# A change to a kernel

A Trainium2 kernel in raw Bass. Each change is traced through the code before it is run; then its result is given, and at the end why.

## The inputs

From the reference program:

~~~python
kernel_name = 'mk_lm_tower_d1_tok_ids256_r4_24edc1'
~~~

The reference program's inputs, by name, type and shape:

~~~text
x: int32 [64, 128]
fside_BS_t: float32 [64, 128]
L0_tok_weight: float32 [64, 256]
L0_attn_Wq: float32 [64, 512]
L0_attn_Wk: float32 [64, 512]
L0_attn_Wv: float32 [64, 512]
L0_attn_Wo: float32 [512, 64]
L0_ffn_router_w1: float32 [64, 32]
L0_ffn_router_b1: float32 [32]
L0_ffn_router_w2: float32 [32, 6]
L0_ffn_router_b2: float32 [6]
L0_ffn_expert_w1: float32 [6, 64, 64]
L0_ffn_expert_b1: float32 [6, 64]
L0_ffn_expert_w2: float32 [6, 64, 64]
L0_ffn_expert_b2: float32 [6, 64]
L0_ffn_expert_w3: float32 [6, 64, 64]
L0_ffn_expert_b3: float32 [6, 64]
~~~

## The kernel

This version passes the check below. Parts that the changes do not touch are left out, as marked.

~~~python
from contextlib import ExitStack
import concourse.bass as bass
from concourse import mybir
F32 = mybir.dt.float32
F32R = mybir.dt.float32r
BF16 = mybir.dt.bfloat16
I32 = mybir.dt.int32
ALU = mybir.AluOpType
ACT = mybir.ActivationFunctionType
AX = mybir.AxisListType
P = 128
D = 64
HEADS = 8
NV = 256
VK = NV // P
NB = 64
S = 128
E = 6
PAIRS = E // 2
EPS = 1e-5
SCALE = float(D) ** 0.5
CG = 8
NG = NV // CG
FB = 16
NF = D // FB
# ... lines 26 to 34 left out
HEAD_ORDER = (0, 2, 4, 6, 1, 3, 5, 7)
T_BANKS = (2, 3, 4, 0)
TB = 8
# ... lines 38 to 54 stand in the diff
        def sb(name, shape, dt=F32, where=ctx):
            return where.enter_context(nc.sbuf_tensor(name, shape, dt))
        PS = ctx.enter_context(nc.psum_tensor("PS", [P, 8, 512], F32))
        cst = sb("cst", [P, C_END])
        ident = cst[:, C_ID:C_ID + P]
        table = sb("table", [P, VK, D])
        xt_i = sb("xt_i", [P, NB], I32)
# ... lines 62 to 79 stand in the diff
        b3hi, b3lo = sb("b3hi", [D, D], F32R, att), sb("b3lo", [D, D], F32, att)
        b3t = sb("b3t", [D, 2, D], F32, att)
        selb2 = sb("selb2", [P, PAIRS, D], F32, att)
        lnt = sb("lnt", [P, 6, VK], F32, att)
        nT = sb("nT", [P, NV], F32, att)
        NDhi, NDlo = sb("NDhi", [P, NV], F32R, att), sb("NDlo", [P, NV], F32R, att)
        xt_f = sb("xt_f", [P, NB], F32, att)
        iota_b = sb("iota_b", [P, NV], BF16, att)
# ... lines 88 to 94 stand in the diff
        setup = ExitStack()
        xc0 = sb("xc0", [P, VK, D], F32, setup)
        sq0 = sb("sq0", [P, VK, D], F32, setup)
        nn0 = sb("nn0", [P, VK, 2, D], F32, setup)
# ... lines 99 to 106 left out
        TS = sb("TS", [P, NG, 2, CG, HEADS], F32R, setup)
        OHt = sb("OHt", [P, 2, OB, NV], BF16, setup)
        As = [sb(f"As{i}", [P, 4, NV], F32, setup) for i in range(2)]
# ... lines 110 to 133 stand in the diff
        WB = [sb(f"WB{i}", [P, PAIRS, TOK]) for i in range(RING)]
        GG = [sb(f"GG{i}", [D, HT]) for i in range(RING)]
        GP = sb("GP", [D, HT], F32R)
        H1 = [sb(f"H1{q}", [P, TOK]) for q in range(PAIRS)]
        H2g = [sb(f"H2g{q}", [P, TOK]) for q in range(PAIRS)]
        OT = sb("OT", [P, HT])
        Y = [sb(f"Y{i}", [P, TB, D]) for i in range(2)]
# ... lines 141 to 163 stand in the diff
        wb_ld = [sem(f"wb_ld{i}") for i in range(RING)]
        gg_ld = [sem(f"gg_ld{i}") for i in range(RING)]
        gg_zero, gp_hi, gp_ready = sem("gg_zero"), sem("gp_hi"), sem("gp_ready")
# ... lines 167 to 177 stand in the diff
            eng.wait_ge(gs_act, 2 * n + 2)
            eng.wait_ge(gs_dve, 2 * n + 2)
            if n == 0:
                eng.wait_ge(ah_dve, 4)
                eng.wait_ge(ah_pool, 4)
                eng.wait_ge(cnt_sb, 1)
                eng.wait_ge(vo_ready, 1)
            if half >= G2_RING and n % 2 == 0:
                eng.wait_ge(o_ps, 4 * ((half - G2_RING) // 2 + 1))
# ... lines 187 to 190 left out
        def unit_sent(eng, n):
            eng.wait_ge(sent_pool[n % GS_RING], 16 * POOL_DMAS * (n // GS_RING + 1))
# ... lines 193 to 196 left out
        def two_banks(b):
            return PS[:, b:b + 2, :].rearrange("p b n -> p (b n)")
        def l2_bank(q):
            return B_X if q == 2 else B_L2
# ... lines 201 to 211 left out
        def over(ap, n):
            return ap.unsqueeze(2).broadcast_to([ap.shape[0], ap.shape[1], n])
# ... lines 214 to 217 left out
        @block.sync
        def _(sp):
            sp.dma_start(table[:], tab.rearrange("(k p) d -> p k d", p=P)).then_inc(ld_tab, 16)
# ... lines 221 to 239 stand in the diff
            x_load(sp, 2)
            for i in range(STEPS + LAG):
                if i < STEPS:
                    if i + 3 < STEPS:
                        sp.wait_ge(oh_b, VK * (i + 2))
                        x_load(sp, i + 3)
                    sp.wait_ge(gt_sb, i + 1)
                    if i >= RING:
                        sp.wait_ge(wb_ld[i % RING], 32 * (i // RING))
                        sp.wait_ge(gg_ld[i % RING], 128 * (i // RING))
                    sp.dma_start(gate_dram[i % RING].rearrange("e (t k) -> t e k", k=S),
                                 GT[i % 2][:]).then_inc(gate_st[i % 2], 16)
                    sp.wait_ge(gate_st[i % 2], 16 * (i // 2 + 1))
                    if i >= RING:
                        sp.wait_ge(h2_sb, PAIRS * (i - RING + 1))
                        sp.wait_ge(gp_ready, i - RING + 1)
                    for e in range(2):
                        src = gate_dram[i % RING].rearrange("(q e) k -> e q k", e=2)[e:e + 1]
                        sp.dma_start(WB[i % RING][e * D:(e + 1) * D, :, :],
                                     src.broadcast_to([D, PAIRS, TOK])).then_inc(wb_ld[i % RING], 16)
                    if i == 0:
                        sp.wait_ge(gg_zero, RING)
                    for w in range(2):
                        for u in range(2):
                            for z in range(2):
# ... lines 265 to 267 left out
                                ).then_inc(gg_ld[i % RING], 16)
                if i >= LAG:
                    s = i - LAG
                    sp.wait_ge(y_sb, s + 1)
                    sp.dma_start(out[s * TB:(s + 1) * TB].rearrange("t p f -> p t f"),
                                 Y[s % 2][:]).then_inc(y_st[s % 2], 16)
            for i in range(2):
                sp.wait_ge(y_st[i], 16 * (STEPS // 2))
        @block.gpsimd
# ... lines 277 to 287 stand in the diff
            pool.wait_ge(const_ready, 2)
            pool.tensor_tensor(lnt[:, 3, :], lnt[:, 2, :], mhalf[:, 0:VK], ALU.pow).then_inc(ln0_pool, 1)
            for t in range(1, 8, 2):
                pool.wait_ge(ah_hi_act, t // 2 + 1)
                rows = slice(4 * t, 4 * t + 4)
                pool.tensor_tensor(AH[D:P, rows, :], As[t % 2][D:P], AH[D:P, rows, :].bitcast(F32),
                                   ALU.subtract).then_inc(ah_pool, 1)
            for n in range(UNITS):
                send_unit(pool, n, range(POOL_DMAS), sent_pool)
            pool.wait_ge(o_ps, NF * 4)
# ... lines 298 to 307 stand in the diff
                pool.wait_ge(r2_ok, i)
                pool.tensor_tensor(r1[:], h, upper(h), ALU.subtract).then_inc(r1_ok, 1)
                pool.wait_ge(r1_ok, i + 1)
# ... lines 311 to 323 stand in the diff
                if i + 1 < STEPS:
# ... lines 325 to 334 stand in the diff
                    cut(i + 3)
# ... lines 336 to 341 stand in the diff
            act.dma_start(b2_s[:], b2).then_inc(ld_b, 16)
            act.dma_start(b3_s[:], b3).then_inc(ld_b, 16)
            act.dma_start(W3s[:], w3.rearrange("(q p) o -> p q o", p=P)).then_inc(ld_w3, 16)
            act.wait_ge(wvo_ps, 1)
            for odd in range(2):
                act.activation(WVO[:, odd::2, :], PS[0:D, 5 + 2 * odd, 0:4 * D].rearrange("p (h o) -> p h o", o=D),
                               ACT.Copy).then_inc(wvo_sb, 1)
            act.wait_ge(nT_ps, 1)
            act.activation(nT[:], PS[:, 6, 0:NV], ACT.Copy).then_inc(nT_sb, 1)
# ... lines 351 to 354 left out
            for k in range(VK):
                act.wait_ge(vo_ps, k + 1)
                act.activation(VOs[:, k, :], PS[:, 6 + k, :], ACT.Copy).then_inc(vo_sb, 1)
# ... lines 358 to 376 left out
            def bd(n):
# ... lines 378 to 381 left out
                for c in range(BD_DVE, CG):
                    ins = act.activation(BD[n % BD_RING][:, :, :, c, :], vo_slice(n), ACT.Copy,
                                         scale=cst[:, C_MASK + c:C_MASK + c + 1])
                ins.then_inc(bd_act, 1)
            def o_evac(m):
# ... lines 387 to 389 left out
                act.activation(O1[m % 2][:], PS[:, B_O + m % 2, :], ACT.Copy).then_inc(o_sb, 1)
            bd(0)
            bd(1)
            for n in range(UNITS):
                if n >= GS_RING:
                    unit_sent(act, n - GS_RING)
                for j in (0, 2):
                    act.wait_ge(g_ps, 4 * n + j + 1)
                    act.activation(Gs[n % GS_RING][:, 2 * j:2 * j + 2, :].rearrange("p g a -> p (g a)"),
                                   PS[:, B_G + j, :], ACT.Copy).then_inc(gs_act, 1)
# ... lines 400 to 403 left out
            for m in range(4 * (NF - 1), 4 * NF):
                o_evac(m)
            def relu1(s, q):
# ... lines 407 to 413 stand in the diff
                    act.wait_ge(y_sb, i - H_RING + 1)
                act.activation(H2[i % H_RING][:].rearrange("p t f -> p (t f)"), PS[:, B_H, :], ACT.Copy)\
                   .then_inc(h_sb, 1)
            def gates_hi(s):
                act.wait_ge(gg_ld[s % RING], 128 * (s // RING + 1))
                if s >= 1:
                    act.wait_ge(l3_ps, s)
# ... lines 421 to 443 stand in the diff
                a, b, s, ahead = i < STEPS, i >= LAG, i - LAG, i + 1 < STEPS
                if ahead:
                    squares(i + 1)
# ... lines 447 to 458 stand in the diff
                if a:
                    act.wait_ge(rt_dve, RT * i + 3)
# ... lines 461 to 471 stand in the diff
                    take_h(i + 2)
                if ahead:
                    rows_out(i + 1)
                if b:
                    act.wait_ge(l3_ps, s + 1)
                    act.activation(OT[:], PS[:, B_Y, :], ACT.Copy).then_inc(ot_sb, 1)
                if a:
# ... lines 479 to 481 left out
                    act.activation(GT[i % 2][:], PS[0:TB * E, B_L2, 0:P], ACT.Copy).then_inc(gt_sb, 1)
        @block.tensor
        def _(pe):
            pe.wait_ge(ld_v, 16)
            pe.wait_ge(ld_o, 16)
            for h in HEAD_ORDER:
                rows = slice(D * (h % 2), D * (h % 2) + D)
# ... lines 489 to 523 left out
            for x, h in enumerate(HEAD_ORDER):
                rows = slice(D * (h % 2), D * (h % 2) + D)
# ... lines 526 to 604 left out
            def gather(i):
                pe.wait_ge(oh_b, VK * (i + 1))
                pe.wait_ge(r2_ok, i + 1)
                if i == 0:
                    pe.wait_ge(h_tab, NF * 4 * VK)
# ... lines 610 to 612 left out
                for t in range(TB):
                    for k in range(VK):
                        for x, part in enumerate(parts):
                            ins = pe.matmul(PS[:, B_H, t * D:(t + 1) * D], OH[i % 2][:, k, t * S:(t + 1) * S],
                                            part[:, k, t * D:(t + 1) * D], start=(k == 0 and x == 0),
# ... lines 618 to 651 stand in the diff
                pe.wait_ge(gate_ready, i + 1)
                if i >= 1:
                    pe.wait_ge(gt_sb, i)
                if i >= LAG:
                    pe.wait_ge(h2_sb, PAIRS * (i - LAG + 1))
                pe.transpose(PS[0:TB * E, B_L2, 0:P], gate[:].rearrange("p t e -> p (t e)"), ident)\
                  .then_inc(gt_ps, 1)
# ... lines 659 to 669 stand in the diff
                if s == 0 and q == 0:
                    pe.wait_ge(ld_w2, 32)
# ... lines 672 to 683 stand in the diff
                if q == 0:
                    if s >= 1:
                        pe.wait_ge(y_sb, s)
                    if s + LAG < STEPS:
                        pe.wait_ge(rt_dve, RT * (s + LAG) + 1)
# ... lines 689 to 691 left out
                if q == PAIRS - 1:
                    pe.wait_ge(gp_ready, s + 1)
                    ins = pe.matmul(PS[:, B_Y, :], BB[:].rearrange("p u o -> p (u o)"), GP[:], start=False, stop=True,
                                    skip_group_check=True)
# ... lines 696 to 705 left out
            for i in range(STEPS + LAG):
                a, b, s, ahead = i < STEPS, i >= LAG, i - LAG, i + 1 < STEPS
# ... lines 708 to 734 left out
        def _(dve):
            dve.wait_ge(ld_tab, 16)
            dve.tensor_reduce(lnt[:, 0, :], table[:], AX.X, ALU.add).then_inc(ln0, 1)
            dve.wait_ge(ln0, 1)
            dve.scalar_tensor_tensor(out=xc0[:], in0=lnt[:, 0, :].unsqueeze(2).broadcast_to([P, VK, D]),
                                     scalar=-1.0 / D, in1=table[:], op0=ALU.mult, op1=ALU.add).then_inc(ln0, 1)
            dve.wait_ge(ln0, 2)
            dve.tensor_tensor(sq0[:], xc0[:], xc0[:], ALU.mult).then_inc(ln0, 1)
            dve.wait_ge(ln0, 3)
            dve.tensor_reduce(lnt[:, 1, :], sq0[:], AX.X, ALU.add).then_inc(ln0, 1)
            dve.wait_ge(ld_c, 16)
            dve.wait_ge(ld_x, 16)
            dve.tensor_copy(iota_b[:], cst[:, C_ROW:C_ROW + NV]).then_inc(x_f, 1)
            dve.tensor_copy(xt_f[:], xt_i[:]).then_inc(x_f, 1)
            dve.wait_ge(x_f, 2)
            def one_hots(a):
                if a >= 2:
                    dve.wait_ge(cnt_ps, a - 1)
                for b in range(OB):
                    ins = dve.tensor_scalar(OHt[:, a % 2, b, :], iota_b[:], xt_f[:, OB * a + b:OB * a + b + 1],
                                            None, ALU.is_equal)
# ... lines 756 to 761 stand in the diff
                                  ALU.mult).then_inc(ln0, 1)
            dve.wait_ge(nT_sb, 1)
            dve.tensor_copy(NDhi[:], nT[:]).then_inc(nd_hi, 1)
            dve.wait_ge(nd_hi, 1)
            dve.tensor_tensor(NDlo[:], nT[:], NDhi[:].bitcast(F32), ALU.subtract).then_inc(nd_lo, 1)
# ... lines 767 to 772 left out
            ins.then_inc(sel_dve, 1)
            dve.tensor_scalar(nb2_s[:], b2_s[:], -1.0, None, ALU.mult).then_inc(sel_dve, 1)
            for b in range(4):
                dve.wait_ge(t_hi, b + 1)
                v = head_pair(TS[D:P, :, 0], b)
                dve.tensor_tensor(v, PS[D:P, T_BANKS[b], :].rearrange("p (h g c) -> p h g c", h=2, c=CG),
                                  v.bitcast(F32), ALU.subtract).then_inc(t_lo, 1)
# ... lines 780 to 783 left out
            for t in range(8):
                if t % 2 == 0:
                    rows = slice(4 * t, 4 * t + 4)
# ... lines 787 to 810 left out
            def table_rows(m):
                fg, j = divmod(m, 4)
                dve.wait_ge(ot_ps, m + 1)
                for k in range(VK):
                    f0 = fg * FB + 2 * j
                    o = Htab[:, k].rearrange("p b (f2 u f) -> p f2 u f b", u=2, f=FB // 2)[:, fg, :, 2 * j:2 * j + 2, :]
                    e = table[:, k].rearrange("p (f2 u f) -> p f2 u f", u=2, f=FB // 2)[:, fg, :, 2 * j:2 * j + 2]
                    for f in range(2):
                        src = PS[:, B_OT + m % 2, (2 * f + k) * P:(2 * f + k + 1) * P].rearrange(
                            "p (u b) -> p u b", u=2)
                        ins = dve.scalar_tensor_tensor(
                            out=o[:, :, f, :], in0=src, scalar=0.0,
                            in1=e[:, :, f].unsqueeze(2).broadcast_to([P, 2, NB]), op0=ALU.max, op1=ALU.add)
                    ins.then_inc(h_tab, 1)
            def mixture_weights(n):
                if n == 0:
                    dve.wait_ge(bias_ps, 1)
# ... lines 828 to 850 stand in the diff
                        dve.scalar_tensor_tensor(out=BB[:, u, :], in0=b3lo[:],
                                                 scalar=cst[0:D, C_BM + 2 + u:C_BM + 3 + u], in1=b3t[:, u, :],
                                                 op0=ALU.mult, op1=ALU.add).then_inc(bias_dve, 1)
            bd(0)
            bd(1)
            for n in range(UNITS):
# ... lines 857 to 863 left out
                    bd(n + 2)
                mixture_weights(n)
# ... lines 866 to 873 stand in the diff
                    dve.wait_ge(h_ps, i - 1)
# ... lines 875 to 880 stand in the diff
                    dve.wait_ge(h_tab, NF * 4 * VK)
                else:
                    dve.wait_ge(h_ps, i)
                dve.tensor_tensor(r1[:], h, upper(h), ALU.subtract).then_inc(r1_ok, 1)
                dve.wait_ge(r1_ok, i + 1)
                dve.tensor_tensor(r2[i % 2][:], r1[:], upper(r1[:]), ALU.subtract).then_inc(r2_ok, 1)
            def centre(i):
                dve.wait_ge(h_sb, i + 1)
                dve.tensor_reduce(st[:, 0, :], H2[i % H_RING][:], AX.X, ALU.add).then_inc(ln_dve, 1)
                dve.wait_ge(ln_dve, 4 * i + 1)
                dve.scalar_tensor_tensor(out=xc[:], in0=over(st[:, 0, :], D), scalar=-1.0 / D,
                                         in1=H2[i % H_RING][:], op0=ALU.mult, op1=ALU.add).then_inc(ln_dve, 1)
            def variance(i):
                dve.wait_ge(ln_act, i + 1)
                dve.tensor_reduce(st[:, 1, :], sq[:], AX.X, ALU.add).then_inc(ln_dve, 1)
# ... lines 896 to 903 stand in the diff
                    dve.wait_ge(wb_ld[s % RING], 32 * (s // RING + 1))
                if s >= 1 and q == 0:
# ... lines 906 to 915 stand in the diff
                ins.then_inc(rt_dve, 1)
# ... lines 917 to 963 stand in the diff
                    dve.wait_ge(y_st[s % 2], 16 * (s // 2))
                dve.tensor_tensor(Y[s % 2][:].rearrange("p (u j) o -> p u j o", u=2),
# ... lines 966 to 973 stand in the diff
            cut(1)
            normalise(0)
            one_hot_ids(2)
            centre(1)
            cut(2)
            for i in range(STEPS + LAG):
# ... lines 980 to 987 stand in the diff
                    normalise(i + 1)
                if a:
# ... lines 990 to 1006 left out
def shape_constants():
# ... lines 1008 to 1014 left out
    for w in range(2):
        for u in range(2):
            for z in range(2):
                for e in range(E):
# ... lines 1019 to 1024 stand in the diff
                for i in range(CG):
                    c[:, C_ROW + k * P + home(r, m) + 4 * i] = k * P + (r * UG + m) * CG + i
    return c
def kernel(x, fside_BS_t, L0_tok_weight, L0_attn_Wq, L0_attn_Wk, L0_attn_Wv, L0_attn_Wo,
# ... lines 1029 to 1036 left out
                 for n, w in (("q", L0_attn_Wq), ("v", L0_attn_Wv))}
    wo = np.asarray(L0_attn_Wo).reshape(D, HEADS * D)
    b3_rows = np.zeros((D, D), np.asarray(L0_ffn_expert_b3).dtype)
# ... lines 1040 to 1046 stand in the diff
        "consts": shape_constants(),
        "tab": np.asarray(L0_tok_weight).T,
        "wk": np.asarray(L0_attn_Wk).reshape(D, D, HEADS).transpose(0, 2, 1).reshape(D, HEADS * D),
# ... lines 1050 to 1061 stand in the diff
        "b3": b3_rows,
    }
    nc = bacc.Bacc("TRN2", target_bir_lowering=False, num_devices=1)
    args = []
    for name in _NAMES:
        arrays[name] = np.ascontiguousarray(arrays[name])
        args.append(nc.dram_tensor(name, arrays[name].shape, mybir.dt.from_np(arrays[name].dtype),
                                   kind="ExternalInput").ap())
# ... lines 1070 to 1073 left out
~~~

## The check

Each version is built for the chip and then run in the instruction-level simulator with its race detector on. The run must end, and the outputs must be finite and agree with the reference within bounds. A version can fail by a data race, a semaphore race, a deadlock, NaN or inf, wrong values, a read of memory that it has not written, or a refusal by the build. The simulator fills memory that was never written with NaN and refuses most reads of bytes that still belong to an earlier tile.

## Change 1, to the kernel above

~~~diff
--- before.py
+++ after.py
@@ -38,17 +38,18 @@
 STEPS = NB // TB
 TOK = TB * S
 HT = TOK // 2
-RT = 18
+RT = 15
 LAG = 2
 RING = 4
 H_RING = 5
-C_ID, C_IOTA, C_MASK, C_SEL, C_BM, C_ROW, C_END = 0, 128, 130, 138, 138 + 192, 334, 334 + 256
+C_ID, C_IOTA, C_MASK, C_SEL, C_BM, C_TIE, C_ROW, C_END = 0, 128, 130, 138, 138 + 192, 334, 370, 370 + 256
 def home(r, m):
     return 64 * (m % 2) + 32 * r + m // 2
 def build(nc, x_flat, x_t, consts, tab, wk, wqt, wvt, wo, rw1, rb1, rw2, rb2,
           w1, b1, w2, b2, w3, b3, out):
     vo_dram = nc.dram_tensor("vo_scratch", (NV, HEADS, D), F32, kind="Internal").ap()
     gate_dram = nc.dram_tensor("gate_scratch", (RING, E, TOK), F32, kind="Internal").ap()
+    ids_dram = nc.dram_tensor("ids_scratch", (1, NB * S), BF16, kind="Internal").ap()
     with ExitStack() as ctx:
         def sem(name):
             return ctx.enter_context(nc.semaphore(name))
@@ -62,18 +63,18 @@
         Htab = sb("Htab", [P, VK, NB, D])
         rb1_s = sb("rb1_s", [P, 1])
         rb2_s = sb("rb2_s", [P, E])
-        R1hi, R1lo = sb("R1hi", [P, P], F32R), sb("R1lo", [P, P], F32R)
-        R2 = sb("R2", [P, E], F32R)
-        W1hi, W1lo = sb("W1hi", [P, E * D], F32R), sb("W1lo", [P, E * D], F32R)
-        b1_s, nb2_s = sb("b1_s", [P, PAIRS]), sb("nb2_s", [P, PAIRS])
-        W2s = sb("W2s", [P, PAIRS, P])
+        R1 = sb("R1", [P, D // 2])
+        R2 = sb("R2", [P, 4 * E])
+        W1s = sb("W1s", [P, E * D])
+        b1_s, nb2_s = sb("b1_s", [P, 2, PAIRS]), sb("nb2_s", [P, PAIRS])
+        W2s = sb("W2s", [P, PAIRS, 2, D])
         W3s = sb("W3s", [P, PAIRS, D])
         BB = sb("BB", [D, 2, D], F32R)
         mhalf = sb("mhalf", [P, TB])
+        xb = [sb(f"xb{i}", [P, TOK], BF16) for i in range(2)]
         att = ExitStack()
-        w1_raw = sb("w1_raw", [P, E * D], F32, att)
-        r1_raw = sb("r1_raw", [P, P], F32, att)
-        r2_raw = sb("r2_raw", [P, E], F32, att)
+        AH = sb("AH", [P, NG, NV], F32R, att)
+        ids_i, ids_b = sb("ids_i", [NB, S], I32, att), sb("ids_b", [NB, S], BF16, att)
         b2_s = sb("b2_s", [P, PAIRS], F32, att)
         b3_s = sb("b3_s", [D, D], F32, att)
         b3f = sb("b3f", [D, D], F32, att)
@@ -88,7 +89,6 @@
         ones_b = sb("ones_b", [P, 2], BF16, att)
         cnt = sb("cnt", [P, VK, NB], F32, att)
         VOp = sb("VOp", [P, 2, NG, D], F32R, att)
-        AH = sb("AH", [P, NG, NV], F32R, att)
         BD = [sb(f"BD{i}", [P, 2, UG, CG, FB], F32R, att) for i in range(BD_RING)]
         Gs = [sb(f"Gs{i}", [P, UG, NV], F32, att) for i in range(GS_RING)]
         O1 = [sb(f"O1{i}", [P, 512], F32, att) for i in range(2)]
@@ -110,24 +110,20 @@
         setup.close()
         G2 = [sb(f"G2{i}", [P, FB, NV], F32, att) for i in range(G2_RING)]
         att.close()
-        xb = [sb(f"xb{i}", [P, TOK], I32) for i in range(2)]
         OH = [sb(f"OH{i}", [P, VK, TOK], BF16) for i in range(2)]
         r1 = sb("r1", [P, VK, TB * D])
         r2 = [sb(f"r2{i}", [P, VK, TB * D], BF16) for i in range(2)]
         H2 = [sb(f"H2{i}", [P, TB, D]) for i in range(H_RING)]
         xc = sb("xc", [P, TB, D])
         sq = sb("sq", [P, TB, D])
-        nrm = sb("nrm", [P, TB, D])
-        NN = sb("NN", [P, TB, 2, D])
+        nrm = sb("nrm", [P, TB // 2, 2, D])
         st = sb("st", [P, 4, TB])
-        X2 = [sb(f"X2{i}", [P, TOK], F32R) for i in range(RING)]
-        RF = sb("RF", [P, TOK])
-        RH = sb("RH", [P, TOK], F32R)
+        X2 = [sb(f"X2{i}", [P, HT]) for i in range(RING)]
+        RH = sb("RH", [P, TOK // 4])
         lg = sb("lg", [P, TB, E])
-        cmp_ = sb("cmp", [P, TB, E, E])
+        lead, beats = sb("lead", [P, TB, E, E]), sb("beats", [P, TB, E, E])
         rank = sb("rank", [P, TB, E])
-        m0, m1, sg = (sb(n, [P, TB, E]) for n in ("m0", "m1", "sg"))
-        ex, ps_, g0, g1 = (sb(n, [P, TB, E]) for n in ("ex", "ps_", "g0", "g1"))
+        ex, second, g1, both = (sb(n, [P, TB, E]) for n in ("ex", "second", "g1", "both"))
         gate = sb("gate", [P, TB, E])
         rt = sb("rt", [P, 8, TB])
         GT = [sb(f"GT{i}", [TB * E, P]) for i in range(2)]
@@ -141,23 +137,23 @@
         ld_tab, ld_c, ld_x, ld_k, ld_q, ld_v, ld_o = (sem(n) for n in (
             "ld_tab", "ld_c", "ld_x", "ld_k", "ld_q", "ld_v", "ld_o"))
         ld_r, ld_w1, ld_b, ld_w2, ld_w3 = (sem(n) for n in ("ld_r", "ld_w1", "ld_b", "ld_w2", "ld_w3"))
-        ln0, ln0_pool, const_ready, nT_ps, nT_sb, nd_hi, nd_lo, x_f, w_hi = (sem(n) for n in (
-            "ln0", "ln0_pool", "const_ready", "nT_ps", "nT_sb", "nd_hi", "nd_lo", "x_f", "w_hi"))
+        ln0, ln0_pool, const_ready, nT_ps, nT_sb, nd_hi, nd_lo, x_f = (sem(n) for n in (
+            "ln0", "ln0_pool", "const_ready", "nT_ps", "nT_sb", "nd_hi", "nd_lo", "x_f"))
+        ld_ids, ids_ok, ids_st = sem("ld_ids"), sem("ids_ok"), sem("ids_st")
         k_ps, k_sb, t_ps, t_hi, t_lo, t_dup = (sem(n) for n in ("k_ps", "k_sb", "t_ps", "t_hi", "t_lo", "t_dup"))
         wvo_ps, wvo_sb, vo_ps, vo_sb, vo_st, vo_ld, vo_hi, vo_ready = (sem(n) for n in (
             "wvo_ps", "wvo_sb", "vo_ps", "vo_sb", "vo_st", "vo_ld", "vo_hi", "vo_ready"))
         oh_ready, cnt_ps, cnt_sb = sem("oh_ready"), sem("cnt_ps"), sem("cnt_sb")
         lg_ps, as_ready, ah_hi, ah_dve, ah_pool = (sem(n) for n in ("lg_ps", "as_ready", "ah_hi", "ah_dve", "ah_pool"))
         ah_hi_act = sem("ah_hi_act")
-        w_lo, bias_ps, sel_dve, bias_dve, w2_zero = (sem(n) for n in (
-            "w_lo", "bias_ps", "sel_dve", "bias_dve", "w2_zero"))
+        bias_ps, sel_dve, bias_dve = sem("bias_ps"), sem("sel_dve"), sem("bias_dve")
         bd_dve, bd_act, g_ps, gs_act, gs_dve = (sem(n) for n in ("bd_dve", "bd_act", "g_ps", "gs_act", "gs_dve"))
         sent_pool = [sem(f"sent_pool{i}") for i in range(GS_RING)]
         o_ps, o_sb, ot_ps, h_tab = (sem(n) for n in ("o_ps", "o_sb", "ot_ps", "h_tab"))
         x_ld = [sem(f"x_ld{i}") for i in range(2)]
         oh_b, r1_ok, r2_ok, h_ps, h_sb = (sem(n) for n in ("oh_b", "r1_ok", "r2_ok", "h_ps", "h_sb"))
-        ln_dve, ln_act, ln_pool, nn_hi, nn_ready = (sem(n) for n in ("ln_dve", "ln_act", "ln_pool", "nn_hi", "nn_ready"))
-        x_ps, x_sb, rh_ps, rf_sb, rh_hi, rh_ready = (sem(n) for n in ("x_ps", "x_sb", "rh_ps", "rf_sb", "rh_hi", "rh_ready"))
+        ln_dve, ln_act, ln_pool = sem("ln_dve"), sem("ln_act"), sem("ln_pool")
+        x_ps, x_sb, rh_ps, rh_sb = (sem(n) for n in ("x_ps", "x_sb", "rh_ps", "rh_sb"))
         rl_ps, rt_dve, ex_act, gate_ready, gt_ps, gt_sb = (sem(n) for n in (
             "rl_ps", "rt_dve", "ex_act", "gate_ready", "gt_ps", "gt_sb"))
         gate_st = [sem(f"gate_st{i}") for i in range(2)]
@@ -167,11 +163,10 @@
         l1_ps, h1_sb, l2_ps, h2_sb, l3_ps, ot_sb, y_ps, y_sb = (sem(n) for n in (
             "l1_ps", "h1_sb", "l2_ps", "h2_sb", "l3_ps", "ot_sb", "y_ps", "y_sb"))
         y_st = [sem(f"y_st{i}") for i in range(2)]
-        cmp_zero = sem("cmp_zero")
         B_G, B_O, B_OT = 0, 4, 6
         B_H, B_X, B_L1, B_L2, B_Y = 0, 1, 3, 5, 7
         def x_load(eng, i):
-            eng.dma_start(xb[i % 2][:], x_flat[:, i * TOK:(i + 1) * TOK].broadcast_to([P, TOK]))\
+            eng.dma_start(xb[i % 2][:], ids_dram[:, i * TOK:(i + 1) * TOK].broadcast_to([P, TOK]))\
                .then_inc(x_ld[i % 2], 16)
         def send_unit(eng, n, mine, done):
             half = n // 2
@@ -221,19 +216,20 @@
             sp.dma_start(cst[:], consts).then_inc(ld_c, 16)
             sp.dma_start(wk_s[:], wk.rearrange("d (q m) -> d q m", m=P)).then_inc(ld_k, 16)
             sp.dma_start(wqt_s[:], wqt.rearrange("(q p) d -> p q d", p=P)).then_inc(ld_q, 16)
-            sp.dma_start(r1_raw[:], rw1).then_inc(ld_r, 16)
-            sp.dma_start(r2_raw[:], rw2).then_inc(ld_r, 16)
+            sp.dma_start(R1[:], rw1).then_inc(ld_r, 16)
+            sp.dma_start(R2[:], rw2).then_inc(ld_r, 16)
             sp.dma_start(rb1_s[:], rb1).then_inc(ld_r, 16)
             sp.dma_start(rb2_s[:], rb2.broadcast_to([P, E])).then_inc(ld_r, 16)
-            sp.dma_start(w1_raw[:], w1).then_inc(ld_w1, 16)
+            sp.dma_start(W1s[:], w1).then_inc(ld_w1, 16)
+            sp.wait_ge(ids_ok, 1)
+            sp.dma_start(ids_dram.rearrange("o (b s) -> (o b) s", s=S), ids_b[:]).then_inc(ids_st, 16)
             sp.wait_ge(vo_sb, VK)
             sp.dma_start(vo_dram.rearrange("(k p) h f -> p k (h f)", p=P), VOs[:]).then_inc(vo_st, 16)
             sp.wait_ge(vo_st, 16)
             for u in range(2):
                 sp.dma_start(VOr[u * D:(u + 1) * D, :, :],
                              vo_dram.rearrange("(g c) h f -> (c h) g f", c=CG)).then_inc(vo_ld, 16)
-            sp.wait_ge(o_ps, NF * 4)
-            sp.wait_ge(h_tab, NF * 4 * VK)
+            sp.wait_ge(ids_st, 16)
             x_load(sp, 0)
             x_load(sp, 1)
             sp.wait_ge(oh_b, VK)
@@ -277,11 +273,9 @@
         def _(pool):
             pool.memset(mhalf[:], -0.5).then_inc(const_ready, 1)
             pool.memset(ones_b[:], 1.0).then_inc(const_ready, 1)
-            pool.memset(W2s[:], 0.0).then_inc(w2_zero, 1)
-            pool.wait_ge(w2_zero, 1)
-            for e in range(2):
-                pool.dma_start(W2s[e * D:(e + 1) * D, :, e * D:(e + 1) * D],
-                               w2.rearrange("(q e) h f -> e h q f", e=2)[e]).then_inc(ld_w2, 16)
+            for u in range(2):
+                pool.dma_start(W2s[u * D:(u + 1) * D].rearrange("h q e f -> h (q e) f"),
+                               w2.rearrange("e h f -> h e f")).then_inc(ld_w2, 16)
             pool.wait_ge(ln0, 4)
             pool.tensor_scalar(lnt[:, 2, :], lnt[:, 1, :], 1.0 / D, EPS, ALU.mult, ALU.add).then_inc(ln0_pool, 1)
             pool.wait_ge(ln0_pool, 1)
@@ -298,10 +292,8 @@
             pool.wait_ge(h_tab, NF * 4 * VK)
             for i in range(RING):
                 pool.memset(GG[i][:], 0.0).then_inc(gg_zero, 1)
-            pool.memset(cmp_[:], 0.0).then_inc(cmp_zero, 1)
             def cut(i):
                 h = table_of(i)
-                pool.wait_ge(nn_ready, i - 1)
                 if i - 3 >= LAG:
                     pool.wait_ge(gp_ready, i - 2 - LAG)
                 pool.wait_ge(h_ps, i)
@@ -311,13 +303,9 @@
                 pool.tensor_tensor(r2[i % 2][:], r1[:], upper(r1[:]), ALU.subtract).then_inc(r2_ok, 1)
             def normalise(i):
                 pool.wait_ge(ln_dve, 4 * i + 3)
-                if i >= 1:
-                    pool.wait_ge(r2_ok, min(i + 2, STEPS))
-                pool.tensor_scalar(st[:, 2, :], st[:, 1, :], 1.0 / D, EPS, ALU.mult, ALU.add).then_inc(ln_pool, 1)
+                pool.tensor_scalar(st[:, 2, :], st[:, 1, :], EPS, None, ALU.add).then_inc(ln_pool, 1)
                 pool.wait_ge(ln_pool, 2 * i + 1)
                 pool.tensor_tensor(st[:, 3, :], st[:, 2, :], mhalf[:], ALU.pow).then_inc(ln_pool, 1)
-                pool.wait_ge(nn_hi, i + 1)
-                pool.tensor_tensor(NN[:, :, 1, :], nrm[:], NN[:, :, 0, :], ALU.subtract).then_inc(nn_ready, 1)
             normalise(0)
             for i in range(STEPS + LAG):
                 s = i - LAG
@@ -325,10 +313,6 @@
                     normalise(i + 1)
                 if s >= 0:
                     pool.wait_ge(gp_hi, s + 1)
-                    if i + 1 < STEPS:
-                        pool.wait_ge(nn_ready, i + 2)
-                    elif s >= 1:
-                        pool.wait_ge(gp_ready, s)
                     pool.tensor_tensor(GP[32:D], GG[s % RING][32:D], GP[32:D].bitcast(F32), ALU.subtract)\
                         .then_inc(gp_ready, 1)
                 if i + 3 < STEPS:
@@ -336,6 +320,7 @@
         @block.scalar
         def _(act):
             act.dma_start(xt_i[:], x_t).then_inc(ld_x, 16)
+            act.dma_start(ids_i[:], x_flat.rearrange("o (b s) -> (o b) s", s=S)).then_inc(ld_ids, 16)
             act.dma_start(wvt_s[:], wvt.rearrange("(q p) d -> p q d", p=P)).then_inc(ld_v, 16)
             act.dma_start(wo_s[:], wo.rearrange("p (h o) -> p h o", o=D)).then_inc(ld_o, 16)
             act.dma_start(b1_s[:], b1).then_inc(ld_b, 16)
@@ -407,7 +392,10 @@
                 act.wait_ge(l1_ps, PAIRS * s + q + 1)
                 if s >= 1:
                     act.wait_ge(l2_ps, PAIRS * (s - 1) + q + 1)
-                act.activation(H1[q][:], two_banks(B_L1), ACT.Relu, bias=b1_s[:, q:q + 1]).then_inc(h1_sb, 1)
+                for u in range(2):
+                    ins = act.activation(H1[q][:, u * HT:(u + 1) * HT], PS[:, B_L1 + u, :], ACT.Relu,
+                                         bias=b1_s[:, u, q:q + 1])
+                ins.then_inc(h1_sb, 1)
             def take_h(i):
                 act.wait_ge(h_ps, i + 1)
                 if i >= H_RING:
@@ -421,23 +409,16 @@
                 act.activation(GP[:], GG[s % RING][:], ACT.Copy).then_inc(gp_hi, 1)
             def squares(i):
                 act.wait_ge(ln_dve, 4 * i + 2)
-                act.activation(sq[:], xc[:], ACT.Square).then_inc(ln_act, 1)
-            def rows_hi(i):
-                act.wait_ge(ln_dve, 4 * i + 4)
-                if i >= 1:
-                    act.wait_ge(nn_ready, i)
-                    act.wait_ge(x_ps, 2 * i)
-                act.activation(NN[:, :, 0, :].bitcast(F32R), nrm[:], ACT.Copy).then_inc(nn_hi, 1)
+                act.activation(sq[:], xc[:], ACT.Square, scale=1.0 / SCALE).then_inc(ln_act, 1)
             def rows_out(i):
-                act.wait_ge(x_ps, 2 * i + 2)
+                act.wait_ge(x_ps, i + 1)
                 if i >= RING:
                     act.wait_ge(l1_ps, PAIRS * (i - RING + 1))
-                act.activation(X2[i % RING][:], two_banks(B_X), ACT.Copy).then_inc(x_sb, 1)
+                act.activation(X2[i % RING][:], PS[:, B_X, :], ACT.Copy).then_inc(x_sb, 1)
             act.wait_ge(ld_b, 48)
             act.wait_ge(ld_r, 64)
             take_h(0)
             squares(0)
-            rows_hi(0)
             take_h(1)
             rows_out(0)
             for i in range(STEPS + LAG):
@@ -447,12 +428,8 @@
                 if a:
                     act.wait_ge(rh_ps, i + 1)
                     if i >= 1:
-                        act.wait_ge(rh_ready, i)
-                    act.activation(RF[:], two_banks(B_X), ACT.Relu, bias=rb1_s[:, 0:1]).then_inc(rf_sb, 1)
-                    act.wait_ge(rf_sb, i + 1)
-                    if i >= 1:
                         act.wait_ge(rl_ps, i)
-                    act.activation(RH[:], RF[:], ACT.Copy).then_inc(rh_hi, 1)
+                    act.activation(RH[:], PS[:, B_X + 1, 0:TOK // 4], ACT.Relu, bias=rb1_s[:, 0:1]).then_inc(rh_sb, 1)
                 if b:
                     relu1(s, 1)
                     gates_hi(s)
@@ -461,11 +438,9 @@
                     act.activation(ex[:], ex[:], ACT.Exp).then_inc(ex_act, 1)
                 if b:
                     relu1(s, 2)
-                if ahead:
-                    rows_hi(i + 1)
                 if a:
-                    act.wait_ge(rt_dve, RT * i + 13)
-                    act.activation(rt[:, 4, :], rt[:, 3, :], ACT.Exp, scale=-1.0).then_inc(ex_act, 1)
+                    act.wait_ge(rt_dve, RT * i + 11)
+                    act.activation(rt[:, 5, :], rt[:, 4, :], ACT.Exp).then_inc(ex_act, 1)
                 if 0 <= s + 1 < STEPS:
                     relu1(s + 1, 0)
                 if i + 2 < STEPS:
@@ -618,34 +593,32 @@
                                             stop=(k == 1 and x == 2))
                 ins.then_inc(h_ps, 1)
             def turn_rows(i):
-                pe.wait_ge(nn_hi, i + 1)
+                pe.wait_ge(ln_dve, 4 * i + 4)
                 if i > LAG:
                     pe.wait_ge(h2_sb, PAIRS * (i - LAG))
-                pe.wait_ge(nn_ready, i + 1)
-                if i >= 1:
-                    pe.wait_ge(rf_sb, i)
-                for t in range(TB):
-                    ins = pe.transpose(PS[:, B_X + t // 4, (t % 4) * P:(t % 4 + 1) * P],
-                                       NN[:, t].rearrange("p u d -> p (u d)"), ident)
-                    if t % 4 == 3:
-                        ins.then_inc(x_ps, 1)
+                for j in range(TB // 2):
+                    ins = pe.transpose(PS[:, B_X, j * P:(j + 1) * P], nrm[:, j].rearrange("p u d -> p (u d)"), ident)
+                ins.then_inc(x_ps, 1)
             def hidden(i):
                 pe.wait_ge(x_sb, i + 1)
                 if i == 0:
-                    pe.wait_ge(w_lo, 4)
-                for part, w in enumerate((R1hi, R1lo)):
-                    for u in range(2):
-                        ins = pe.matmul(PS[:, B_X + u, :], w[:], X2[i % RING][:, u * HT:(u + 1) * HT],
-                                        start=(part == 0), stop=(part == 1), skip_group_check=True)
+                    pe.wait_ge(ld_r, 64)
+                if i >= 1:
+                    pe.wait_ge(rh_sb, i)
+                for j in range(4):
+                    rows = slice(j // 2 * D, j // 2 * D + D)
+                    ins = pe.matmul(PS[32 * j:32 * j + 32, B_X + 1, 0:TOK // 4], R1[rows, :],
+                                    X2[i % RING][rows, j % 2 * (HT // 2):(j % 2 + 1) * (HT // 2)],
+                                    start=True, stop=True, skip_group_check=True)
                 ins.then_inc(rh_ps, 1)
             def router(i):
-                pe.wait_ge(rh_ready, i + 1)
+                pe.wait_ge(rh_sb, i + 1)
                 if i > LAG:
                     pe.wait_ge(y_sb, i - LAG)
                 elif i >= 1:
                     pe.wait_ge(rt_dve, RT * (i - 1) + 1)
-                for t in range(TB):
-                    ins = pe.matmul(PS[:, B_Y, t * E:(t + 1) * E], RH[:, t * P:(t + 1) * P], R2[:],
+                for c in range(2):
+                    ins = pe.matmul(PS[:, B_Y, c * 4 * E:(c + 1) * 4 * E], RH[:, c * P:(c + 1) * P], R2[:],
                                     start=True, stop=True)
                 ins.then_inc(rl_ps, 1)
             def turn_gates(i):
@@ -659,11 +632,12 @@
             def layer1(s, q):
                 if PAIRS * s + q >= 1:
                     pe.wait_ge(h1_sb, PAIRS * s + q)
-                for part, w in enumerate((W1hi, W1lo)):
-                    for u in range(2):
-                        ins = pe.matmul(PS[:, B_L1 + u, :], w[:, q * P:(q + 1) * P],
-                                        X2[s % RING][:, u * HT:(u + 1) * HT], start=(part == 0), stop=(part == 1),
-                                        skip_group_check=True)
+                if s == 0 and q == 0:
+                    pe.wait_ge(ld_w1, 16)
+                for u in range(2):
+                    rows = slice(u * D, (u + 1) * D)
+                    ins = pe.matmul(PS[:, B_L1 + u, :], W1s[rows, q * P:(q + 1) * P], X2[s % RING][rows, :],
+                                    start=True, stop=True)
                 ins.then_inc(l1_ps, 1)
             def layer2(s, q):
                 pe.wait_ge(h1_sb, PAIRS * s + q + 1)
@@ -672,12 +646,13 @@
                 if q == 0:
                     pe.wait_ge(gt_sb, min(s + LAG, STEPS))
                 if q == 2:
-                    pe.wait_ge(rf_sb, min(s + LAG + 1, STEPS))
+                    pe.wait_ge(rh_sb, min(s + LAG + 1, STEPS))
                 elif PAIRS * s + q >= 1:
                     pe.wait_ge(h2_sb, PAIRS * s + q)
-                for u in range(2):
-                    ins = pe.matmul(PS[:, l2_bank(q) + u, :], W2s[:, q, :], H1[q][:, u * HT:(u + 1) * HT],
-                                    start=True, stop=True)
+                for u, e in ((0, 0), (0, 1), (1, 1), (1, 0)):
+                    rows = slice((u ^ e) * D, (u ^ e) * D + D)
+                    ins = pe.matmul(PS[e * D:(e + 1) * D, l2_bank(q) + u, :], W2s[rows, q, e, :],
+                                    H1[q][rows, u * HT:(u + 1) * HT], start=True, stop=True, skip_group_check=True)
                 ins.then_inc(l2_ps, 1)
             def layer3(s, q):
                 pe.wait_ge(h2_sb, PAIRS * s + q + 1)
@@ -756,6 +731,8 @@
                 ins.then_inc(oh_ready, 1)
             one_hots(0)
             one_hots(1)
+            dve.wait_ge(ld_ids, 16)
+            dve.tensor_copy(ids_b[:], ids_i[:]).then_inc(ids_ok, 1)
             dve.wait_ge(ln0_pool, 2)
             for u in range(2):
                 dve.tensor_tensor(nn0[:, :, u, :], xc0[:], lnt[:, 3, :].unsqueeze(2).broadcast_to([P, VK, D]),
@@ -828,23 +805,12 @@
                     dve.tensor_tensor(b3f[:], PS[0:D, 6, 0:D], b3_s[:], ALU.add).then_inc(bias_dve, 1)
                     dve.wait_ge(bias_dve, 1)
                     dve.tensor_copy(b3hi[:], b3f[:]).then_inc(bias_dve, 1)
-                    dve.wait_ge(ld_r, 64)
-                    dve.tensor_copy(R1hi[:], r1_raw[:]).then_inc(w_hi, 1)
-                    dve.tensor_copy(R2[:], r2_raw[:]).then_inc(w_hi, 1)
-                    dve.wait_ge(ld_w1, 16)
-                    dve.tensor_copy(W1hi[:], w1_raw[:]).then_inc(w_hi, 1)
                 if n == 1:
                     dve.wait_ge(bias_dve, 2)
                     dve.tensor_tensor(b3lo[:], b3f[:], b3hi[:].bitcast(F32), ALU.subtract).then_inc(bias_dve, 1)
                     for u in range(2):
                         dve.tensor_scalar(b3t[:, u, :], b3hi[:].bitcast(F32), cst[0:D, C_BM + u:C_BM + u + 1], None,
                                           ALU.mult).then_inc(bias_dve, 1)
-                    dve.wait_ge(w_hi, 3)
-                    dve.tensor_tensor(R1lo[:], r1_raw[:], R1hi[:].bitcast(F32), ALU.subtract).then_inc(w_lo, 1)
-                    for r in (32, 96):
-                        dve.tensor_tensor(R2[r:r + 32], r2_raw[r:r + 32], R2[r:r + 32].bitcast(F32), ALU.subtract)\
-                           .then_inc(w_lo, 1)
-                    dve.tensor_tensor(W1lo[:], w1_raw[:], W1hi[:].bitcast(F32), ALU.subtract).then_inc(w_lo, 1)
                 if n == 2:
                     dve.wait_ge(bias_dve, 5)
                     for u in range(2):
@@ -866,8 +832,6 @@
                 for m in contraction_after(n):
                     if m >= 1:
                         table_rows(m - 1)
-            for m in range(4 * (NF - 1) - 1, 4 * NF):
-                table_rows(m)
             def one_hot_ids(i):
                 dve.wait_ge(x_ld[i % 2], 16 * (i // 2 + 1))
                 if i >= 2:
@@ -875,6 +839,10 @@
                 for k in range(VK):
                     dve.tensor_scalar(OH[i % 2][:, k, :], xb[i % 2][:], cst[:, C_IOTA + k:C_IOTA + k + 1], None,
                                       ALU.is_equal).then_inc(oh_b, 1)
+            one_hot_ids(0)
+            one_hot_ids(1)
+            for m in range(4 * (NF - 1) - 1, 4 * NF):
+                table_rows(m)
             def cut(i):
                 h = table_of(i)
                 if i == 0:
@@ -896,8 +864,10 @@
             def normalise(i):
                 dve.wait_ge(ln_pool, 2 * i + 2)
                 if i >= 1:
-                    dve.wait_ge(nn_ready, i)
-                dve.tensor_tensor(nrm[:], xc[:], over(st[:, 3, :], D), ALU.mult).then_inc(ln_dve, 1)
+                    dve.wait_ge(x_ps, i)
+                dve.tensor_tensor(nrm[:].rearrange("p j u d -> p u j d"), xc[:].rearrange("p (u j) d -> p u j d", u=2),
+                                  over(st[:, 3, :], D).rearrange("p (u j) d -> p u j d", u=2), ALU.mult)\
+                   .then_inc(ln_dve, 1)
             def gate2(s, q):
                 dve.wait_ge(l2_ps, PAIRS * s + q + 1)
                 if q == 0:
@@ -906,10 +876,6 @@
                     dve.wait_ge(l3_ps, s)
                 dve.scalar_tensor_tensor(out=H2g[q][:], in0=two_banks(l2_bank(q)), scalar=nb2_s[:, q:q + 1],
                                          in1=WB[s % RING][:, q, :], op0=ALU.max, op1=ALU.mult).then_inc(h2_sb, 1)
-            def hidden_lo(i):
-                dve.wait_ge(rh_hi, i + 1)
-                dve.tensor_tensor(RH[D:P, :], RF[D:P, :], RH[D:P, :].bitcast(F32), ALU.subtract)\
-                   .then_inc(rh_ready, 1)
             def count_it(ins):
                 ins.then_inc(rt_dve, 1)
             def then(ins, n):
@@ -917,47 +883,42 @@
                 dve.wait_ge(rt_dve, n)
             def rank_experts(i):
                 n = RT * i
-                if i == 0:
-                    dve.wait_ge(cmp_zero, 1)
                 dve.wait_ge(rl_ps, i + 1)
-                then(dve.tensor_tensor(lg[:], PS[:, B_Y, 0:TB * E].rearrange("p (t e) -> p t e", e=E),
-                                       rb2_s[:].unsqueeze(1).broadcast_to([P, TB, E]), ALU.add), n + 1)
+                then(dve.tensor_tensor(lg[:].rearrange("p (j c) e -> p j c e", c=2),
+                                       PS[:, B_Y, 0:TB * E].rearrange("p (c j e) -> p j c e", c=2, e=E),
+                                       rb2_s[:].unsqueeze(1).unsqueeze(1).broadcast_to([P, TB // 2, 2, E]),
+                                       ALU.add), n + 1)
                 count_it(dve.tensor_reduce(rt[:, 0, :], lg[:], AX.X, ALU.max))
-                for e in range(E):
-                    if e == 2:
-                        dve.wait_ge(rt_dve, n + 2)
-                        count_it(dve.tensor_tensor(ex[:], lg[:], over(rt[:, 0, :], E), ALU.subtract))
-                    if e > 0:
-                        last = dve.tensor_tensor(cmp_[:, :, e, 0:e], lg[:, :, 0:e], over(lg[:, :, e], e), ALU.is_ge)
-                    if e < E - 1:
-                        last = dve.tensor_tensor(cmp_[:, :, e, e + 1:E], lg[:, :, e + 1:E],
-                                                 over(lg[:, :, e], E - 1 - e), ALU.is_gt)
-                then(last, n + 4)
-                then(dve.tensor_reduce(rank[:], cmp_[:], AX.X, ALU.add), n + 5)
-                count_it(dve.tensor_scalar(m0[:], rank[:], 0.0, None, ALU.is_equal))
-                then(dve.tensor_scalar(m1[:], rank[:], 1.0, None, ALU.is_equal), n + 7)
-                count_it(dve.tensor_tensor(sg[:], m0[:], m1[:], ALU.subtract))
+                then(dve.tensor_tensor(lead[:], lg[:].unsqueeze(2).broadcast_to([P, TB, E, E]),
+                                       lg[:].unsqueeze(3).broadcast_to([P, TB, E, E]), ALU.subtract), n + 3)
+                count_it(dve.tensor_tensor(ex[:], lg[:], over(rt[:, 0, :], E), ALU.subtract))
+                then(dve.tensor_tensor(beats[:], lead[:],
+                                       cst[:, C_TIE:C_TIE + E * E].rearrange("p (e f) -> p e f", f=E).unsqueeze(1)
+                                       .broadcast_to([P, TB, E, E]), ALU.is_ge), n + 5)
+                count_it(dve.tensor_reduce(rank[:], beats[:], AX.X, ALU.add))
             def two_best(i):
                 n = RT * i
                 dve.wait_ge(ex_act, 2 * i + 1)
-                dve.wait_ge(rt_dve, n + 8)
-                count_it(dve.tensor_reduce(rt[:, 1, :], ex[:], AX.X, ALU.add))
-                then(dve.tensor_tensor(ps_[:], ex[:], sg[:], ALU.mult), n + 10)
-                count_it(dve.tensor_reduce(rt[:, 2, :], ps_[:], AX.X, ALU.add))
-                then(dve.reciprocal(rt[:, 5, :], rt[:, 1, :]), n + 12)
-                count_it(dve.tensor_tensor(rt[:, 3, :], rt[:, 2, :], rt[:, 5, :], ALU.mult))
+                dve.wait_ge(rt_dve, n + 6)
+                count_it(dve.scalar_tensor_tensor(out=second[:], in0=rank[:], scalar=1.0, in1=ex[:],
+                                                  op0=ALU.is_equal, op1=ALU.mult))
+                then(dve.tensor_reduce(rt[:, 1, :], ex[:], AX.X, ALU.add), n + 8)
+                count_it(dve.tensor_reduce(rt[:, 3, :], second[:], AX.X, ALU.add))
+                then(dve.reciprocal(rt[:, 2, :], rt[:, 1, :]), n + 10)
+                count_it(dve.scalar_tensor_tensor(out=rt[:, 4, :], in0=rt[:, 3, :], scalar=-1.0, in1=rt[:, 2, :],
+                                                  op0=ALU.add, op1=ALU.mult))
             def gates(i):
                 n = RT * i
                 dve.wait_ge(ex_act, 2 * i + 2)
-                then(dve.tensor_scalar(rt[:, 6, :], rt[:, 4, :], 1.0, None, ALU.add), n + 14)
-                then(dve.reciprocal(rt[:, 7, :], rt[:, 6, :]), n + 15)
-                count_it(dve.tensor_tensor(rt[:, 5, :], rt[:, 4, :], rt[:, 7, :], ALU.mult))
-                count_it(dve.tensor_tensor(g0[:], m0[:], over(rt[:, 7, :], E), ALU.mult))
-                dve.wait_ge(rt_dve, n + 16)
-                then(dve.tensor_tensor(g1[:], m1[:], over(rt[:, 5, :], E), ALU.mult), n + 18)
+                count_it(dve.scalar_tensor_tensor(out=g1[:], in0=rank[:], scalar=1.0, in1=over(rt[:, 5, :], E),
+                                                  op0=ALU.is_equal, op1=ALU.mult))
+                then(dve.tensor_scalar(rt[:, 6, :], rt[:, 5, :], 1.0, None, ALU.add), n + 13)
+                count_it(dve.reciprocal(rt[:, 7, :], rt[:, 6, :]))
+                then(dve.scalar_tensor_tensor(out=both[:], in0=rank[:], scalar=0.0, in1=g1[:],
+                                              op0=ALU.is_equal, op1=ALU.add), n + 15)
                 if i >= 1:
                     dve.wait_ge(gt_ps, i)
-                dve.tensor_tensor(gate[:], g0[:], g1[:], ALU.add).then_inc(gate_ready, 1)
+                dve.tensor_tensor(gate[:], both[:], over(rt[:, 7, :], E), ALU.mult).then_inc(gate_ready, 1)
             def result(s):
                 dve.wait_ge(y_ps, s + 1)
                 if s >= 2:
@@ -966,8 +927,6 @@
                                   PS[:, B_Y, :].rearrange("p (j u o) -> p u j o", u=2, o=D),
                                   H2[s % H_RING][:].rearrange("p (u j) o -> p u j o", u=2), ALU.add).then_inc(y_sb, 1)
             cut(0)
-            one_hot_ids(0)
-            one_hot_ids(1)
             dve.wait_ge(sel_dve, 2)
             centre(0)
             variance(0)
@@ -980,8 +939,6 @@
                 a, b, s, ahead = i < STEPS, i >= LAG, i - LAG, i + 1 < STEPS
                 if ahead:
                     variance(i + 1)
-                if a:
-                    hidden_lo(i)
                 if b:
                     gate2(s, 0)
                 if ahead:
@@ -1019,6 +976,9 @@
                     row = 32 * w + 12 * u + 6 * z + e
                     c[(e % 2) * D:(e % 2 + 1) * D, C_SEL + (e // 2) * D + row] = 1
                     c[row, C_BM + 2 * z + u] = 1
+    for e in range(E):
+        for f in range(E):
+            c[:, C_TIE + e * E + f] = 0.0 if f < e else 1.2e-38 if f > e else 3e38
     for k in range(VK):
         for r in range(2):
             for m in range(UG):
@@ -1040,7 +1000,12 @@
     for w in range(2):
         for k in range(4):
             b3_rows[32 * w + 6 * k:32 * w + 6 * k + E] = np.asarray(L0_ffn_expert_b3)
-    w1 = np.asarray(L0_ffn_expert_w1).transpose(1, 0, 2).reshape(D, E * D)
+    w1 = np.asarray(L0_ffn_expert_w1).transpose(1, 0, 2)
+    b1 = np.asarray(L0_ffn_expert_b1)
+    swapped = [e ^ 1 for e in range(E)]
+    rw2 = np.zeros((P, 4 * E), np.asarray(L0_ffn_router_w2).dtype)
+    for j in range(4):
+        rw2[32 * j:32 * j + 32, j * E:(j + 1) * E] = np.asarray(L0_ffn_router_w2)
     arrays = {
         "x_flat": x.reshape(1, NB * S),
         "x_t": x.T,
@@ -1050,12 +1015,12 @@
         "wqt": np.concatenate([head_rows["q"]] * 2, axis=1),
         "wvt": head_rows["v"],
         "wo": np.concatenate([wo, wo]),
-        "rw1": np.tile(np.asarray(L0_ffn_router_w1), (2, 4)),
+        "rw1": np.tile(np.asarray(L0_ffn_router_w1), (2, 1)),
         "rb1": np.tile(np.asarray(L0_ffn_router_b1), 4).reshape(P, 1),
-        "rw2": np.tile(np.asarray(L0_ffn_router_w2), (4, 1)),
+        "rw2": rw2,
         "rb2": np.asarray(L0_ffn_router_b2).reshape(1, E),
-        "w1": np.concatenate([w1, w1]),
-        "b1": np.asarray(L0_ffn_expert_b1).reshape(PAIRS, P).T,
+        "w1": np.concatenate([w1, w1[:, swapped]]).reshape(P, E * D),
+        "b1": np.stack([b1.reshape(PAIRS, P), b1[swapped].reshape(PAIRS, P)]).transpose(2, 0, 1),
         "w2": np.asarray(L0_ffn_expert_w2),
         "b2": np.asarray(L0_ffn_expert_b2).reshape(PAIRS, P).T,
         "w3": np.asarray(L0_ffn_expert_w3).reshape(E * D, D),
~~~

### Trace

1. The diff in order.
 - RT goes from 18 to 15, C_TIE adds 36 constants, and `ids_dram` is new.
 - R1, R2, W1s, b1_s and W2s take new shapes. `xb` (BF16) moves out to persistent space. AH moves to the front of `att`, with `ids_i` and `ids_b` behind it.
 - NN, RF, cmp_, m0, m1, sg, ps_ and g0 go. X2 is halved, and nrm and RH are reshaped. lead, beats, second and both are new.
 - Semaphores w_hi, w_lo, w2_zero, cmp_zero, nn_hi, nn_ready, rf_sb, rh_hi and rh_ready go. ld_ids, ids_ok, ids_st and rh_sb come.
 - SP stores ids and loads xb earlier. Pool loses the zeroing and the low part of NN.
 - ACT has a two-part relu, a scaled square, one-bank rows_out and a single RH write.
 - PE has packed transposes, a four-quadrant hidden, a two-matmul router, and layers 1 and 2 on 64 rows a matmul.
 - DVE converts ids, runs one_hot_ids earlier, and has new ranking and gate chains. Host arrays follow.

2. Ids path. ACT queues the load of `ids_i` with ld_ids 16. DVE waits 16, casts to `ids_b` and raises ids_ok. SP waits 1, stores and raises ids_st to 16, and SP waits 16 before `x_load(sp, 0)`. Ids below 256 are exact in BF16. The chain is closed at each hop.

3. Do early one-hots hit live bytes? OH is the first allocation after `att.close()`. Two OH tensors take 2·2·1024·2 = 8192 bytes, while AH, now first in `att`, takes 32·256·4 = 32768 bytes. OH therefore lies inside AH. AH serves the G matmuls. `one_hot_ids(0)` follows the DVE unit loop; the DVE evacuation waits on g_ps are in left-out lines, and G matmul production precedes gs_dve. Nothing printed contradicts AH being finished. The removed SP waits on o_ps and h_tab matter only for xb, which no longer shares bytes with attention tensors.

4. Token layout. nrm is [P, j, u, D] for tile t = 4u+j. Transpose j puts u·64+d on partitions and j·128 in columns of bank 1. X2 is then [128, 512], half u on rows u·64. Hidden block j' = 2u+jj takes columns jj·256, so tile = 4u+2jj+c = 2j'+c. Router column c·24+6j'+e is viewed as `p (c j e)` and written to `p (j c) e`. The indices agree. R2 is block diagonal, 128×24.

5. Hidden's four matmuls all have start=True in bank 2, but at partitions 0, 32, 64 and 96. The Trainium skill's PSUM page says first_mm clears bits by bank and quadrant, so they do not disturb each other. Each completes in one matmul anyway.

6. Layers 1 and 2. For u=1, W1s rows 64: hold swapped experts, so H1 rows (1^e)·64 hold expert 2q+e. Layer 2 reads `rows = (u ^ e) * D` and W2s, which holds both copies, and writes partitions e·64. b1_s is stacked (2,3,128) and transposed to (128,2,3), and it matches. ld_w2 reaches 32 from two DMAs. layer1 waits ld_w1 16, and hidden(0) waits ld_r 64.

7. Bank reuse. hidden(i) waits rh_sb i before overwriting bank 2. turn_rows(i) waits h2_sb 3(i-2), which frees banks 1 and 2 from layer2(i-3, 2). layer2(s, 2) waits rh_sb s+3. Earlier reads of bank 1 by rows_out are covered by hidden's x_sb wait. This closes.

8. Norm. ln_dve counts 4 per step. squares scales by 1/8, so the sum is already the mean. turn_rows waits 4i+4, and nrm's rewrite waits x_ps i (one increment per step now). Pool's GP writes remain chained: gp_hi s+1 follows l3_ps s, which follows gp_ready s. Pool's cut keeps r2_ok i and h_ps i.

9. rt_dve counts from n = 15i: lg 1, max 2, lead 3, ex 4, beats 5, rank 6; second 7, sum 8, rt3 9, reciprocal 10, rt4 11; g1 12, rt6 13, rt7 14, both 15. RT = 15 agrees. ACT's second Exp waits 15i+11, which is rt4. router and layer3 wait RT·k+1, which is still lg.

10. Does ACT's first Exp wait for the right count? Old order: lg 1, max 2, ex 3, last comparison 4. The ACT line between the hunks ending at old line 458 and starting at 461 is unchanged: `act.wait_ge(rt_dve, RT * i + 3)`, followed by `act.activation(ex[:], ex[:], ACT.Exp)`. New count 3 is the `then(dve.tensor_tensor(lead[:] ...), n + 3)`. The write `count_it(dve.tensor_tensor(ex[:], ...))` is count 4. DVE itself waits for n+3 and only then issues it.

11. Could another wait cover it? At i=0, b is false, so relu1(s,1), gates_hi and relu1(s,2) do not run. ACT has just issued the RH activation, which precedes router and count 1. When rt_dve reaches 3, ACT starts reading and rewriting ex in place while DVE starts writing the same 48 floats. At i=4 the wait is 63 and ex is count 64; gates_hi and relu1 wait l1_ps, l2_ps, gg_ld and l3_ps, none tied to count 64. At i=7 it is 108 against 109. Nothing orders the pair in any step.

12. Later order: DVE's two_best waits ex_act 2i+1 and rt_dve n+6, which orders its reads only after both writers, not the writers with each other. At i=0 ACT may also read leftover bytes in ex, possibly leading to NaN or wrong gates, but that depends on the same unordered pair.

13. The other places close on printed lines. The fault is an off-by-one wait present in all eight steps: ACT's Exp and DVE's subtraction both access ex without order. With the detector on, a data race on ex is forecast to come first. Bad values or NaN rank behind it.

Verdict before the run: it fails with a data race (chance of passing: 4 in 100).

### Result

The version failed with a data race.

~~~text
RaceCondition: Single-core race (core 0)
READ(ex) without proper synchronization with prior op WRITE(ex) which is DVE instruction #303, but this READ is only synchronized with DVE instructions through #302.
Prior Instruction I-3184 : DVE TensorTensor wait:S[rt_dve]>=3 out=[dt.float32@ex_set:[[48, 128], [1, 48]]] in=[dt.float32@lg_set:[[48, 128], [1, 48]], dt.float32@rt_set:[[64, 128], [1, 8], [0, 6]]] op=AluOpType.subtract  update:S[rt_dve]++1
Current Instruction I-753 : ACT Activation wait:S[rt_dve]>=3 out=[dt.float32@ex_set:[[48, 128], [1, 48]]] in=[dt.float32@ex_set:[[48, 128], [1, 48]], 0, 1, 0] func=ActivationFunctionType.Exp  update:S[ex_act]++1
~~~

## Trying a fix

Steps 10 and 11 of the trace found this: DVE's subtraction into `ex`, I-3184, supplies count `RT * i + 4`, while ACT's Exp, I-753, waits for 3. At `i` = 0 these are the message's write #303 and the read synchronized only through #302. The wait needs count 4.

~~~diff
--- before.py
+++ after.py
@@ -435,5 +435,5 @@
                     gates_hi(s)
                 if a:
-                    act.wait_ge(rt_dve, RT * i + 3)
+                    act.wait_ge(rt_dve, RT * i + 4)
                     act.activation(ex[:], ex[:], ACT.Exp).then_inc(ex_act, 1)
                 if b:
~~~

Count 4 of each step is the subtraction's own increment, so the in-place Exp follows both the write and its inputs. DVE reaches count 4 without ACT's Exp, so no cycle arises. The later increment 5 follows count 4 on the same engine, as in the old chain. No space or total changes. The remaining risk is a fault hidden by the early stop, chiefly the early one-hots over `AH` or the new layouts. Chance of passing: 83 in 100.

The patched version failed with a data race.

~~~text
RaceCondition: Serialization hazard (Pool instruction with Q7 core 2 reading SBUF partitions 32-47 then Pool instruction with Q7 core 0 reading SBUF partitions 32-47): the earlier instruction is Pool instruction #159 and engine Pool is only synchronized with Pool instructions through #158 when the current instruction issues; two Q7 cores both reading, or both writing, the same 16 SBUF partitions at the same time can corrupt data and hang the Pool engine (seen on trn2 hardware). Make the Pool engine wait for the earlier instruction's completion before it issues the current one.
Earlier instruction:
I-440 :  PL TensorTensor wait:S[ln_pool]>=7 out=[dt.float32@st_set+24:[[32, 128], [1, 8]]] in=[dt.float32@st_set+16:[[32, 128], [1, 8]], dt.float32@mhalf_set:[[8, 128], [1, 8]]] op=AluOpType.pow  update:S[ln_pool]++1
Current instruction:
[cut]
~~~

### A second try, on top of the first

The run shows the `ex` race gone; a second fault, which it hid, now appears. The earlier instruction, I-440, Pool's #159, is `normalise(3)`'s pow: its wait is `ln_pool` 7. The current instruction is cut off, but at `i` = 2 the next printed Pool compute is the `GP[32:D]` subtraction. Its core 0 starts at partition 32, where core 2 read in the pow over 128 partitions. It waits only for `gp_hi`. Change 1 deleted `nn_ready`, `i + 2`, which covered the preceding normalise. After `normalise(i + 1)`, `ln_pool` is 2(i + 2), held at 16 once steps end. Waiting for that before the subtraction covers the pow. Elsewhere, `cut(i + 3)` already waits for `gp_ready` s + 1, and `normalise(7)` after GP's s = 3 is likely ordered through `l3_ps`, `squares(7)` and `ln_dve` 31.

~~~diff
--- before.py
+++ after.py
@@ -314,4 +314,5 @@
                 if s >= 0:
                     pool.wait_ge(gp_hi, s + 1)
+                    pool.wait_ge(ln_pool, 2 * min(i + 2, STEPS))
                     pool.tensor_tensor(GP[32:D], GG[s % RING][32:D], GP[32:D].bitcast(F32), ALU.subtract)\
                         .then_inc(gp_ready, 1)
~~~

At `i` = 2 the wait is for 8, the pow's own increment, and Pool issued that pow before waiting, so no cycle arises. From `i` = 6 the count is 16, the total of eight steps with two increments each. No increment or allocation changes. The reverse handover, `GP` to `normalise(7)`, rests on a left-out `l3_ps` increment. Later faults in the one-hots, layouts or values could still appear, but the printed waits support a pass. Chance of passing: 84 in 100.

The patched version passed the check.

The run confirms both waits together; the patched version was not run on a chip. It cures both faults, and the `ln_pool` wait adds no needless hold: at `i` = 7 its 16 has already been met. It gives up the overlap of Pool's pow with the `GP` subtraction. The order from `GP` (s = 3) to `normalise(7)` rests on a guess at a left-out `l3_ps` increment; an explicit `gp_ready` wait there would state it.

## Why change 1 failed

Two rules decide the case. The first is the checker's: a read must be synchronized with the prior write. A count proves only the increments up to it. In the passing kernel the increments ran lg 1, max 2, `ex` subtraction 3, last comparison 4, so the unchanged wait for 3 on ACT proved `ex` written.

The second is also the checker's: two Q7 cores must not read, or write, the same 16 partitions at once. The Trainium skill's GPSIMD page says that a core starts the next Pool instruction as soon as its own share is done, so program order alone does not protect them. Cores are counted from the operand's start partition, so a full-height instruction followed by one on `GP[32:D]` needs a wait. The `nn_ready` wait before the subtraction gave it, until the change removed NN's low part and that wait with it.

A chip would be exposed to the first fault too (not run). The Trainium skill's architecture overview says that engines run in parallel, synchronize only through semaphores, and that unsynced access to the same memory is a real hazard. Exp could take old or partly written `ex`, or DVE could overwrite its result. The second hazard is real on trn2 as well: it can corrupt data and hang the Pool engine.

The trace in hindsight. The forecast was right, by the right cause. Steps 10 and 11 decided it: 15·4+3 = 63 against 64 and 15·7+3 = 108 against 109 recount correctly.

Step 13 is false in "The other places close on printed lines". The `ex` race hid a second fault on printed lines, Pool's pow against the `GP` subtraction. Step 8 followed the data through the `GP` writes but did not ask what the deleted wait `pool.wait_ge(nn_ready, i + 2)` did for the Q7 cores. Step 3 had itself put the `g_ps` waits in left-out lines, so its view that AH is finished before the early one-hots rested on lines not shown. Step 1 is wrong on one detail: `W1s` keeps the shape `[P, E * D]` of `W1hi`; what changes is its type and its contents.

The patched version passed, so the check found no fault in the early one-hots or the new layouts. Whether step 12's NaN could have appeared in the failing version stays open.

To carry over. When a change reorders, inserts or removes instructions that increment a shared counting semaphore, renumber every increment and match each wait for that semaphore, on every engine and in unchanged lines too, to the instruction that it must follow. When it deletes a wait along with its data, ask what else that wait ordered, such as two Pool instructions whose operands start at different partitions, so that different Q7 cores serve the same 16 partitions.
